# A change to a kernel

A Trainium2 kernel in raw Bass. Each change is traced through the code before it is run; then its result is given, and at the end why.

## The kernel

This version passes the check below. Parts that the changes do not touch are left out, as marked.

~~~python
from contextlib import ExitStack
import numpy as np
import concourse.bass as bass
from concourse import mybir
F32 = mybir.dt.float32
BF16 = mybir.dt.bfloat16
F32R = mybir.dt.float32r
I32 = mybir.dt.int32
ALU = mybir.AluOpType
ACT = mybir.ActivationFunctionType
AX = mybir.AxisListType
P = 128
B, S, D = 4, 256, 128
CTX = 256
T = B * S
NT = T // P
TPB = S // P
# ... lines 18 to 23 left out
        self.engine, self.semaphore, self.count = engine, semaphore, 0
    def then(self, instruction):
        self.count += 1
        instruction.then_inc(self.semaphore, 1)
        self.engine.wait_ge(self.semaphore, self.count)
class Count:
    def __init__(self, semaphore, base):
        self.semaphore, self.base = semaphore, base
    def at(self, n):
        return self.semaphore, self.base + n
class Norm:
    def __init__(self, k, name, turns=True):
# ... lines 36 to 38 left out
        self.ready = k.sem(f"{name}_ready")
# ... lines 40 to 42 left out
    def statistics(self, dve, chain, n, src, eps, rms, h, places=None, twice=False):
# ... lines 44 to 63 left out
    def half(self, dve, chain, n, src, dst, eps, h):
# ... lines 65 to 67 left out
        for t in range(h * NT // 2, (h + 1) * NT // 2):
            dve.tensor_scalar(dst[:, t, :], src[:, t, :], k.mean_var[:, t, 0:1], k.rstd[:, t:t + 1],
                              ALU.subtract, ALU.mult).then_inc(self.ready, 1)
# ... lines 71 to 76 left out
    def vector(self, dve, chain, n, src, dst, eps, rms=False, twice=False, between=None):
# ... lines 78 to 82 left out
        for t in range(NT):
# ... lines 84 to 90 left out
            ins.then_inc(self.ready, 1)
# ... lines 92 to 99 left out
    def tensor(self, pe, n, src, banks=(6, 7)):
        k = self.k
        for t in range(NT):
            pe.wait_ge(self.ready, NT * n + t + 1)
# ... lines 104 to 112 left out
def packed_attention(k, name, number, NH, HD, key_tiles, masked, eps, W, ahead=None, split=None):
    NHG = NH // 4
    R_MASK = 96
    R_MAX = R_MASK + (1 if masked else 0)
    ROWS = R_MAX + 3
    NK = key_tiles * P
    STEPS = NHG * key_tiles
# ... lines 120 to 137 stand in the diff
    qp = [k.carve(BF16, T) for _ in range(3)]
    kp = [k.carve(BF16, T) for _ in range(3)]
    k.carve_back(mark)
    PT = [k.carve(F32, 4 * S) for _ in range(2)]
    OT = k.carve(F32, NHG, T)
# ... lines 143 to 145 left out
    if masked:
        k.carve_from(WORK - 5 * T // 2)
        c32 = k.carve(F32, T)
        cp = [k.carve(BF16, T) for _ in range(3)]
    q_dram, k_dram = k.q_dram[number], k.k_dram[number]
# ... lines 151 to 157 stand in the diff
    biased = count("biased", 4 if masked else 0)
    part = count("part", 8)
    rest = count("rest", 8)
    c_part = count("c_part", 2 if masked else 0)
# ... lines 162 to 175 stand in the diff
    av_out = count("av_out", B * NHG)
    den_psum = count("den_psum", 1)
    den_ready = count("den_ready", 1)
    wide_ready = count("wide_ready", NT)
# ... lines 180 to 183 left out
    def first_of(m):
        return 4 * (m // 2) + m % 2 + 1
    def last_of(m):
        return first_of(m) + 2
    def piece(m):
# ... lines 189 to 194 stand in the diff
            ahead.pe_ends(pe)
        k.norm.tensor(pe, use, k.xn)
        pe.wait_ge(k.weights[name], 16)
        if masked:
            pe.wait_ge(k.ctxT_ready, 4)
        for h in range(2):
            cols = slice(h * HALF, (h + 1) * HALF)
            if masked:
                for c in range(2):
                    ins = pe.matmul(bank[2 + h][:, :], W("k")[:, c, :], k.ctxT[:, c, cols], start=c == 0, stop=c == 1)
                ins.then_inc(k_psum.semaphore, 1)
        for h in range(2):
            cols = slice(h * HALF, (h + 1) * HALF)
            pe.wait_ge(k.norm.T_ready, 2 * use + h + 1)
# ... lines 209 to 221 stand in the diff
                    for c in range(2):
                        ins = pe.matmul(bank[7][:, t * P:(t + 1) * P], k.ctxT[:, c, tt * P:(tt + 1) * P],
                                        W("v")[:, c, :], start=c == 0, stop=c == 1)
                else:
                    ins = pe.matmul(bank[7][:, t * P:(t + 1) * P], k.xnT[:, tt * P:(tt + 1) * P], W("v"),
                                    start=True, stop=True)
            ins.then_inc(v_psum.semaphore, 1)
        def first_pass(b, n):
            g = b * NG1 + n
            if g >= 2:
                pe.wait_ge(*p1_max.at(g - 1))
# ... lines 233 to 240 stand in the diff
            hg, kt = s // key_tiles, s % key_tiles
            if g >= 2:
# ... lines 243 to 250 stand in the diff
            for t in range(b * TPB, (b + 1) * TPB):
                first = S + (t * NHG + hg) * 4
                ins = pe.matmul(bank[6][:, first:first + 4], OT[:, hg, t * P:(t + 1) * P], W("pick"),
                                start=True, stop=True)
            if b == B - 1 and hg == NHG - 1:
                ins.then_inc(den_psum.semaphore, 1)
        def weighted_values(b, s):
            g = b * STEPS + s
            hg, kt = s // key_tiles, s % key_tiles
            pe.wait_ge(*p2_exp.at(g + 1))
            if s == 0:
                pe.wait_ge(*v_sb.at(b + 1))
            if kt == 0 and g >= 1:
                denominators(*divmod(b * NHG + hg - 1, NHG))
            for j in range(4):
                ins = pe.matmul(bank[6][SLOT * j:SLOT * (j + 1), 0:S], VA[b % 2][:, kt, 4 * hg + j, :],
# ... lines 267 to 302 stand in the diff
            if t >= 3:
                pe.wait_ge(*normed.at(t - 2))
            for hg in range(NHG):
                ins = pe.matmul(bank[1 + t % 3][:, hg * P:(hg + 1) * P], RX[t % 2][:, hg * P:(hg + 1) * P],
                                k.ident[:, :], start=True, stop=True)
# ... lines 308 to 324 left out
    def scalar(act):
        k.norm.scalar(act, use, k.xnT)
        for pair in range(2):
            for m in (2 * pair, 2 * pair + 1):
                src, f32, parts, cols = piece(m)
                if masked:
                    act.wait_ge(*biased.at(m + 1))
                    src = f32[:, cols]
                else:
                    act.wait_ge(*(k_psum, q_psum)[m % 2].at(PIECES[m][1] + 1))
                act.activation(parts[0][:, cols], src, ACT.Copy).then_inc(part.semaphore, 1)
            for m in (2 * pair, 2 * pair + 1):
# ... lines 337 to 366 stand in the diff
                act.wait_ge(*bc_psum.at(t - 1))
            act.activation(RX[t % 2].rearrange("p (h s) -> p h s", h=NH),
                           R[:, t, :].unsqueeze(2).broadcast_to([P, NH, SLOT]), ACT.Copy).then_inc(wide_ready.semaphore, 1)
    def gpsimd(pool):
        if not masked:
            pool.wait_ge(k.x_tiles, NT * (number - 1))
        def chained(ins):
            k.pool_count += 1
# ... lines 375 to 397 stand in the diff
        pool.wait_ge(k.pool_chain, k.pool_count)
# ... lines 399 to 404 stand in the diff
            return dram.rearrange("(h i d) t -> i h d t", h=NH, i=3)[i]
        def rows_of(dram, first, n, b):
            return dram.rearrange("(h r) t -> r h t", h=NH)[first * HD:(first + n) * HD, :, b * S:(b + 1) * S]
        def store_half(h):
            dram = {"k": k_dram, "q": q_dram}
            for i in range(3):
                for m in (2 * h, 2 * h + 1):
                    if i < 2:
                        sp.wait_ge(*part.at((first_of, last_of)[i](m)))
                    else:
                        sp.wait_ge(*rest.at(last_of(m)))
                    parts, cols = piece(m)[2:]
                    sp.dma_start(by_part(dram[PIECES[m][0]], i)[:, :, cols], parts[i][:, cols])\
                        .then_inc(stored.semaphore, 16)
# ... lines 419 to 448 stand in the diff
        if not masked:
            sp.wait_ge(*fill_done.at(1))
            for share in range(SHARES):
                load_context(0, share)
        store_half(0)
        load(0, 0)
# ... lines 455 to 492 stand in the diff
            for m in range(4):
                src, f32, parts, cols = piece(m)
                dve.wait_ge(*(k_psum, q_psum)[m % 2].at(PIECES[m][1] + 1))
                dve.scalar_tensor_tensor(out=f32[:, cols], in0=src, scalar=W(("bk", "bq")[m % 2]),
                                         in1=k.mask_bc[:, cols], op0=ALU.add, op1=ALU.mult).then_inc(biased.semaphore, 1)
        for pair in range(2):
            for m in (2 * pair, 2 * pair + 1):
                src, f32, parts, cols = piece(m)
                dve.wait_ge(*part.at(first_of(m)))
                dve.tensor_tensor(f32[:, cols], f32[:, cols] if masked else src, parts[0][:, cols], ALU.subtract)\
                    .then_inc(rest.semaphore, 1)
            for m in (2 * pair, 2 * pair + 1):
                src, f32, parts, cols = piece(m)
# ... lines 506 to 522 stand in the diff
            src = bank[7][:, 0:TPB * P].rearrange("p (t h d) -> p t h d", t=TPB, h=NH)
            if masked:
                tmp = vtmp[:, 0:TPB * P].rearrange("p (t n) -> p t n", t=TPB)
                chain.then(dve.tensor_tensor(tmp, bank[7][:, 0:TPB * P].rearrange("p (t n) -> p t n", t=TPB),
                                             W("bv").unsqueeze(1).broadcast_to([P, TPB, P]), ALU.add))
# ... lines 528 to 539 left out
            ins.then_inc(v_sb.semaphore, 1)
        def row_maxima(b, n):
            g = b * NG1 + n
            t, h0 = n % TPB, n // TPB * HPG
# ... lines 544 to 582 stand in the diff
                dve.wait_ge(*out_psum.at(t - 1))
            dve.tensor_tensor(OTn[t % 2], OT[:, :, t * P:(t + 1) * P],
                              bank[1 + t % 3][:, 0:NHG * P].rearrange("p (g n) -> p g n", g=NHG), ALU.mult)\
# ... lines 586 to 590 left out
    def take_output(dve, b, hg):
        dve.wait_ge(*av_done.at(STEPS * b + (hg + 1) * key_tiles))
        dve.tensor_copy(OT[:, hg, b * S:(b + 1) * S], k.bank[6][:, 0:S]).then_inc(av_out.semaphore, 1)
# ... lines 594 to 600 left out
def dense_experts(k, name, number, E, W, routing):
    ROUNDS = 4 if routing else 1
    FT = 4
    ITEMS = 2 * E
    TPH = NT // 2
# ... lines 606 to 616 left out
    def count(what, total):
        return k.count(f"experts_{what}", total)
# ... lines 619 to 637 left out
        bank = k.bank
# ... lines 639 to 704 left out
    def scalar(act):
        bank = k.bank
# ... lines 707 to 715 left out
        def take_half(r, h):
            act.wait_ge(*turned.at(2 * (r - 1) + h + 1))
            act.activation(k.xnT[:, h * HALF:(h + 1) * HALF], bank[6 + h], ACT.Copy).then_inc(T_ready.semaphore, 1)
        for r in range(ROUNDS):
# ... lines 720 to 730 left out
            act.activation(th, m2, ACT.Tanh, scale=0.5).then_inc(tanh_ready.semaphore, 1)
# ... lines 732 to 736 left out
    def vector(dve, chain):
        bank = k.bank
# ... lines 739 to 744 left out
        for r in range(ROUNDS):
# ... lines 746 to 769 left out
            for i in range(ITEMS):
# ... lines 771 to 774 left out
                if i == 2:
                    dve.wait_ge(*combined.at(g))
                    for h in range(2):
                        dve.wait_ge(*b2_psum.at(2 * r + h + 1))
                        part = acc[:, h * TPH:(h + 1) * TPH, :]
# ... lines 780 to 803 left out
def routed_rounds(k, name, number, E, W, ahead):
# ... lines 805 to 807 left out
    ITEMS = TURNS * E
    TPH = NT // 2
# ... lines 810 to 826 left out
    def count(what, total):
        return k.count(f"experts_{what}", total)
# ... lines 829 to 854 left out
    def tensor(pe):
        bank = k.bank
# ... lines 857 to 901 left out
        def rows_of(h, dst):
            pe.wait_ge(*combined.at(ITEMS - E * (1 - h)))
            for t in range(TPH):
                at = h * HALF + t * P
                ins = pe.transpose(dst[:, t * P:(t + 1) * P], curT[:, at:at + P], k.ident[:, :])
            ins.then_inc(rows_psum.semaphore, 1)
# ... lines 908 to 932 left out
        bank = k.bank
# ... lines 934 to 966 left out
        for part, words in ((cwT[0:LOW, :], T), (choose[0:LOW + E, :], E * P)):
# ... lines 968 to 990 left out
        bank = k.bank
# ... lines 992 to 1067 left out
    def gpsimd(pool):
        k.norm.gpsimd(pool, use)
        pool.wait_ge(*zeros.at(2))
        for part in rows_of_parts:
            rows = choose[part, :].rearrange("p (e n) -> p e n", e=E)
# ... lines 1073 to 1099 left out
def gated_attention(k, name, number, W):
    NH, E = 8, 8
    HD = P
    GROUPS = NT * 2 * NH
    scale = float(HD) ** -0.5
# ... lines 1105 to 1112 left out
    PR, PT = (k.region["C"][:, i * B * TPB * S:(i + 1) * B * TPB * S].rearrange("p (b t n) -> p b t n", b=B, t=TPB)
# ... lines 1114 to 1118 left out
    free_d, at = k.region["D"], RING * HALF_E * P
    scaled = [free_d[:, i * HALF_E * P:(i + 1) * HALF_E * P].rearrange("p (e n) -> p e n", e=HALF_E) for i in range(RING)]
    rest = [free_d[:, at + i * P:at + (i + 1) * P] for i in range(2)]
    n1, n2, tp = (k.carve(F32, NT, NH) for _ in range(3))
    og = [k.carve(F32, NT, E) for _ in range(2)]
    den, NM, rec = k.carve(F32, 2, NT), k.carve(F32, NT), k.carve(F32, NT)
# ... lines 1125 to 1166 left out
        bank = k.bank
# ... lines 1168 to 1231 left out
    def scalar(act):
        bank = k.bank
# ... lines 1234 to 1247 left out
        def scale_products(n, scalars):
# ... lines 1249 to 1251 left out
            for e in range(HALF_E):
                ins = act.activation(scaled[n % RING][:, e, :], bank[2 * (n % 2)][:, e * P:(e + 1) * P], ACT.Copy,
                                     scale=scalars[:, n % NT, e:e + 1])
# ... lines 1255 to 1305 left out
        bank = k.bank
# ... lines 1307 to 1434 left out
        self.k, self.W = k, W
# ... lines 1436 to 1442 left out
        self.before = k.carve(F32, TPB)
# ... lines 1444 to 1462 left out
        self.z_ready = k.sem("patch_z_ready")
# ... lines 1464 to 1483 left out
    def pool_rstd(self, pool):
        self.k.norm_ctx.gpsimd(pool, 0, self.k.ctx_work)
# ... lines 1486 to 1490 left out
        bank = self.k.bank
# ... lines 1492 to 1497 left out
    def dve_hits(self, dve, chain):
        dve.wait_ge(self.consts, 1)
        dve.wait_ge(self.ends_psum, 1)
        chain.then(dve.tensor_scalar(self.ends.rearrange("p (b t) -> p t b", t=TPB),
                                     self.k.bank[4][:, 0:NT].rearrange("p (t b) -> p t b", t=TPB), 1.0, None, ALU.subtract))
        chain.then(dve.tensor_scalar(self.wrap, self.ends, 0.0, float(S), ALU.is_lt, ALU.mult))
        chain.then(dve.tensor_tensor(self.ends, self.ends, self.wrap, ALU.add))
        for t in range(NT):
            ins = dve.tensor_scalar(self.hit[:, t, :], self.column, self.ends[:, t:t + 1], None, ALU.is_equal)
        ins.then_inc(self.hit_ready, 1)
    def pe_counts(self, pe):
        pe.wait_ge(self.hit_ready, 1)
        for b in range(B):
            for t in range(TPB):
                for j in range(TPB):
                    ins = pe.matmul(self.k.bank[5][:, b * TPB + t:b * TPB + t + 1],
                                    self.hit[:, b * TPB + j, t * P:(t + 1) * P], self.ones16[:, 0:1],
                                    start=j == 0, stop=j == TPB - 1)
        ins.then_inc(self.count_psum, 1)
    def dve_bounds(self, dve):
        dve.wait_ge(self.count_psum, 1)
        dve.tensor_scalar(self.bound, self.k.bank[5][:, 0:NT], 1.0, None, ALU.min).then_inc(self.bound_ready, 1)
    def pe_plugs(self, pe):
        pe.wait_ge(self.bound_ready, 1)
        for b in range(B):
            for t in range(TPB):
                ins = pe.matmul(self.k.bank[4 + b // 2][:, (b % 2) * S:(b % 2 + 1) * S],
                                self.bound[:, b * TPB + t:b * TPB + t + 1].broadcast_to([P, P]), self.upto16[:, t, :],
                                start=t == 0, stop=t == TPB - 1)
        ins.then_inc(self.plug_psum, 1)
    def act_decays(self, act):
        act.wait_ge(self.plug_psum, 1)
        flat = [self.decay[j].rearrange("p b s -> p (b s)").rearrange("p (a n) -> p a n", a=2) for j in range(TPB)]
        for j in range(TPB):
            act.activation(flat[j], self.k.pair(4), ACT.Relu, bias=self.before[:, j:j + 1]).then_inc(self.gap_ready, 1)
        for j in range(TPB):
            act.wait_ge(self.gap_ready, j + 1)
            act.activation(self.decay[j], self.decay[j], ACT.Exp, scale=-DT).then_inc(self.decay_ready, 1)
    def dve_statistics(self, dve, chain):
        dve.wait_ge(self.k.ctx_loaded, 16)
        for h in range(2):
            self.k.norm_ctx.statistics(dve, chain, 0, self.k.ctx_sb, 1e-5, True, h, self.k.ctx_work)
    def dve_rows(self, dve, chain):
        k = self.k
        rstd = k.ctx_work["rstd"]
        dve.wait_ge(k.weights["l2x"], 16)
        dve.wait_ge(k.norm_ctx.rstd_ready, 2)
        chain.then(dve.tensor_scalar(rstd, rstd, KEEP, None, ALU.mult))
        for t in range(NT):
            ins = dve.scalar_tensor_tensor(out=self.u[:, t, :], in0=k.ctx_sb[:, t, 0:D], scalar=rstd[:, t:t + 1],
                                           in1=self.W("g_init"), op0=ALU.mult, op1=ALU.mult)
        ins.then_inc(self.u_ready, 1)
    def dve_keep(self, dve):
        for j in range(TPB):
            dve.wait_ge(self.decay_ready, j + 1)
            flat = self.decay[j].rearrange("p b s -> p (b s)").rearrange("p (a n) -> p a n", a=2)
            dve.scalar_tensor_tensor(out=flat, in0=self.k.pair(4), scalar=self.least[:, j:j + 1], in1=flat,
                                     op0=ALU.is_ge, op1=ALU.mult).then_inc(self.kept, 1)
    def pe_sums(self, pe):
        pe.wait_ge(self.kept, TPB)
        pe.wait_ge(self.u_ready, 1)
        for t in range(NT):
            b = t // TPB
            for j in range(TPB):
                ins = pe.matmul(self.k.bank[4 + t // 4][:, (t % 4) * P:(t % 4 + 1) * P],
                                self.decay[j][:, b, (t % TPB) * P:(t % TPB + 1) * P], self.u[:, b * TPB + j, :],
                                start=j == 0, stop=j == TPB - 1)
            if t % 4 == 3:
                ins.then_inc(self.sums_psum, 1)
    def dve_take(self, dve):
        for h in range(2):
            dve.wait_ge(self.sums_psum, h + 1)
            dve.tensor_tensor(self.z[:, 4 * h:4 * h + 4, :], self.k.bank[4 + h].rearrange("p (t d) -> p t d", t=4),
                              self.W("b").unsqueeze(1).broadcast_to([P, 4, P]), ALU.add).then_inc(self.z_ready, 1)
# ... lines 1572 to 1612 left out
def null_key_attention(k, name, number, W):
    PAIRS, DH = 8, 64
    NK = S + 1
    ITEMS = 2 * B
# ... lines 1617 to 1624 left out
    scale = float(DH) ** -0.5
# ... lines 1626 to 1628 left out
    PR = [k.carve(F32, TPB, NK) for _ in range(4)]
    PT = [k.carve(F32, TPB, S) for _ in range(4)]
# ... lines 1631 to 1644 left out
    NM, den, rec = (k.carve(F32, 4, TPB) for _ in range(3))
# ... lines 1646 to 1669 left out
        bank = k.bank
# ... lines 1671 to 1763 left out
        bank = k.bank
# ... lines 1765 to 1803 left out
    def vector(dve, chain):
        bank = k.bank
# ... lines 1806 to 1841 left out
        for g in range(0, ITEMS * PAIRS, 2):
            more = g + 2 < ITEMS * PAIRS
# ... lines 1844 to 1858 left out
        rows = k.pair(6).rearrange("p a (t d) -> p (a t) d", t=4)
# ... lines 1860 to 1903 left out
def sparse_experts(k, name, number, W):
# ... lines 1905 to 1908 left out
    PAIRS = E // 2
# ... lines 1910 to 1922 left out
    ident = k.late("ident_now", F32R, P)
# ... lines 1924 to 1936 left out
    at = 3 * NT * E
    maxima, top, place, slot, wide_slot, total, gate, fits = (free_x[:, at + i * NT:at + (i + 1) * NT] for i in range(8))
# ... lines 1939 to 1979 left out
    def made(c):
        return 2 * (c % 2)
    def tensor(pe):
        bank = k.bank
# ... lines 1984 to 2081 left out
        bank = k.bank
# ... lines 2083 to 2091 left out
        for g, (first, end) in enumerate(groups):
# ... lines 2093 to 2123 left out
    def vector(dve, chain):
        bank = k.bank
# ... lines 2126 to 2158 left out
        def rows_of(c):
            if c >= RING:
                dve.wait_ge(*back_done.at(c - RING + 1))
            for s in range(c * CHUNK, (c + 1) * CHUNK):
                dve.tensor_scalar(from_slot[:, s % (RING * CHUNK), :], slots_wide, slot_id[:, s:s + 1], None, ALU.is_equal)\
                    .then_inc(from_slot_ready, 1)
# ... lines 2165 to 2211 left out
def build(nc, dram, out, last_stage=8):
    with ExitStack() as ctx:
# ... lines 2214 to 2218 left out
        ahead = PatchAhead(k, k.weight_views("l2x", L2X), AHEAD_AT)
# ... lines 2220 to 2241 left out
        def _(pe):
# ... lines 2243 to 2245 left out
        def _(act):
# ... lines 2247 to 2249 left out
        def _(dve):
            chain = Chain(dve, k.sem("vector_chain"))
# ... lines 2252 to 2254 left out
        def _(pool):
# ... lines 2256 to 2258 left out
        def _(sp):
# ... lines 2260 to 2264 left out
class Kit:
    def __init__(self, nc, ctx, dram):
        self.nc, self.ctx, self.dram = nc, ctx, dram
# ... lines 2268 to 2272 left out
        self.ctxT = sb("ctxT", [P, 2, T])
        self.ident = sb("ident", [P, P])
# ... lines 2275 to 2290 left out
        self.work = self.work_extent.enter_context(nc.sbuf_tensor("front_work", [P, WORK], F32))
        self.psum = ctx.enter_context(nc.psum_tensor("psum", [P, 8, HALF], F32))
        self.bank = [self.psum[:, i, :] for i in range(8)]
        self.at = 0
        self.counts = {}
        self.c_stored = self.sem("c_stored")
        self.q_dram = {n: dram["scratch"](f"q_parts{n}") for n in (0, 2)}
        self.k_dram = {n: dram["scratch"](f"k_parts{n}") for n in (0, 2)}
        self.c_dram = dram["scratch"]("ctx_parts")
# ... lines 2300 to 2318 left out
    def count(self, name, total):
        if name not in self.counts:
            self.counts[name] = [self.sem(name), 0]
        semaphore, base = self.counts[name]
        self.counts[name][1] += total
        return Count(semaphore, base)
    def pair(self, i):
        return self.psum[:, i:i + 2, :]
    def carve(self, dtype, *shape):
        size = int(np.prod(shape))
        words = size if dtype != BF16 else size // 2
        flat = self.work[:, self.at:self.at + words]
        self.at += words
        assert self.at <= WORK, (self.at, WORK)
        if dtype != F32:
            flat = flat.bitcast(dtype)
        names = [f"a{i}" for i in range(len(shape))]
        if len(shape) == 1:
            return flat
        return flat.rearrange(f"p ({' '.join(names)}) -> p {' '.join(names)}", **dict(zip(names, shape)))
# ... lines 2339 to 2341 left out
        self.at = mark
    def carve_from(self, start):
        self.at = start
# ... lines 2345 to 2350 left out
        self.work = self.work_extent.enter_context(self.nc.sbuf_tensor("rounds_work", [P, WORK - REGION_B - parts], F32))
    def open_later(self):
        self.work_extent.close()
        self.split_extent.close()
        self.region["A"] = self.ctx.enter_context(self.nc.sbuf_tensor("region_a", [P, 8192], F32))
# ... lines 2356 to 2358 left out
    def open_gated(self):
        self.work_extent.close()
        self.region["B"] = self.work_extent.enter_context(self.nc.sbuf_tensor("region_b", [P, REGION_B], F32))
# ... lines 2362 to 2367 left out
    def open_null(self):
        self.work_extent.close()
        self.region["B"] = self.work_extent.enter_context(self.nc.sbuf_tensor("region_b_last", [P, REGION_B], F32))
# ... lines 2371 to 2381 left out
    def loads_of(self, name):
        return 16 * (len(TERMS) + (3 + 1 if name == "l0x" else 3 + 3))
    def weight_views(self, name, layout, *more):
        region, at = WEIGHTS[name]
        views = {}
        if more:
            rest = self.weight_views(*more)
# ... lines 2389 to 2398 left out
    def load_weights(self, engine, dram, name):
        region, at = WEIGHTS[name]
        src = dram[name]
# ... lines 2402 to 2408 stand in the diff
PARTS = 5120
WORK = REGION_B + 18090
WEIGHTS = {"l0x": ("D", 0), "l0f": ("C", 0), "l1x": ("D", 1290), "l1f": ("D", 2320), "l1v": ("A", 0), "l1o": ("B", 0), "l2x": ("E", 0),
# ... lines 2412 to 2425 left out
def load_and_prepare(k, dram):
# ... lines 2427 to 2442 left out
    def gpsimd(pool):
        pool.memset(k.minus_half[:, :], -0.5)
        pool.memset(k.ident[:, :], 0.0).then_inc(k.pool_chain, 1)
# ... lines 2446 to 2453 left out
    def sync(sp):
        sp.dma_start(k.x[:, :, :], dram["x"]).then_inc(k.x_loaded, 16)
        sp.dma_start(k.ctx_sb[:, :, :], dram["ctx"]).then_inc(k.ctx_loaded, 16)
        sp.dma_start(k.mask_bc[:, :], dram["mask"].partition_broadcast(P)).then_inc(k.mask_loaded, 16)
        sp.dma_start(k.mask_col[:, :], dram["mask_col"]).then_inc(k.mask_loaded, 16)
        sp.dma_start(k.lens[:, :], dram["lens"]).then_inc(k.mask_loaded, 16)
# ... lines 2460 to 2462 left out
    def load_later(sp, names):
        for name in names:
            k.load_weights(sp, dram, name)
    k.load_later = load_later
# ... lines 2467 to 2485 left out
def rows(v):
# ... lines 2487 to 2528 left out
def kernel(**inputs):
# ... lines 2530 to 2539 left out
    dram, fed = {}, {}
    for name, a in arrays.items():
        fed[f"in_{name}"] = a
        dram[name] = nc.dram_tensor(f"in_{name}", a.shape, mybir.dt.from_np(a.dtype), kind="ExternalInput").ap()
    dram["scratch"] = lambda name: nc.dram_tensor(name, (3 * P, T), BF16, kind="Internal").ap()
# ... lines 2545 to 2548 left out
~~~

## The check

Each version is built for the chip and then run in the instruction-level simulator with its race detector on. The run must end, and the outputs must be finite and agree with the reference within bounds. A version can fail by a data race, a semaphore race, a deadlock, NaN or inf, wrong values, a read of memory that it has not written, or a refusal by the build. The simulator fills memory that was never written with NaN and refuses most reads of bytes that still belong to an earlier tile.

## Change 1, to the kernel above

~~~diff
--- before.py
+++ after.py
@@ -120,18 +120,26 @@
     NG1 = TPB * NH * NK // HALF
     HPG = HALF // NK
     PER = NG1 // STEPS
-    LAG = STEPS if masked else 2
+    UNITS = 2
+    HGU = NHG // UNITS
+    SU = STEPS // UNITS
+    GU = NG1 // UNITS
+    LAG = SU + (3 if masked else 4)
+    ALL = B * STEPS
+    BUFS = B if masked else 2
     SHARES = 1 if masked else 2
+    HPU = NH // UNITS
     HPS = NH // SHARES
     scale = float(HD) ** -0.5
+    VALUES_AT = 5 if masked else LAG - 1
     assert PER * STEPS == NG1 and NH * HD == D and len(TERMS) * HD <= R_MASK
     k.carve_from(0)
-    QS = [k.carve(BF16, NH, S) for _ in range(2)]
-    KS = [k.carve(BF16, NH, NK) for _ in range(2)]
+    QS = [k.carve(BF16, NH, S) for _ in range(BUFS)]
+    KS = [k.carve(BF16, NH, NK) for _ in range(BUFS)]
     VA = [k.carve(F32, key_tiles, NH, SLOT) for _ in range(2)]
     NM = k.carve(F32, B, NH, TPB)
-    NMr = k.carve(F32, P)
-    NMp = [k.carve(BF16, P) for _ in range(3)]
+    NMr = [k.carve(F32, P) for _ in range(2)]
+    NMp = [[k.carve(BF16, P) for _ in range(3)] for _ in range(2)]
     vtmp = k.carve(F32, HALF)
     mark = k.carve_mark()
     q32, k32 = k.carve(F32, T), k.carve(F32, T)
@@ -151,7 +159,7 @@
     use = k.norm_use[number]
     def count(what, total):
         return k.count(f"packed_{what}", total)
-    fill_done = count("fill_done", 2)
+    fill_done = count("fill_done", BUFS + 1 if masked else 2)
     q_psum = count("q_psum", 2)
     k_psum = count("k_psum", 2)
     v_psum = count("v_psum", B)
@@ -162,14 +170,17 @@
     c_rest = count("c_rest", 2 if masked else 0)
     stored = count("stored", 16 * 12)
     c_stored = k.c_stored
-    loaded = [[count(f"loaded{i}{j}", 2 * k.loads_of(name)) for j in range(SHARES)] for i in range(2)]
+    if masked:
+        loaded = [[count(f"loaded{i % 2}{i // 2}", k.loads_of(name))] for i in range(BUFS)]
+    else:
+        loaded = [[count(f"loaded{i}{j}", 2 * k.loads_of(name)) for j in range(SHARES)] for i in range(BUFS)]
     v_sb = count("v_sb", B)
     p1_psum = count("p1_psum", B * NG1)
     p1_max = count("p1_max", B * NG1)
-    nm_psum = count("nm_psum", B)
-    nm_part = count("nm_part", 2 * B)
-    nm_rest = count("nm_rest", 2 * B)
-    nm_loaded = count("nm_loaded", 48 * B)
+    nm_psum = count("nm_psum", UNITS * B)
+    nm_part = count("nm_part", 2 * UNITS * B)
+    nm_rest = count("nm_rest", 2 * UNITS * B)
+    nm_loaded = [count(f"nm_loaded{i}", 48 * UNITS * B // 2) for i in range(2)]
     p2_psum = count("p2_psum", B * STEPS)
     p2_exp = count("p2_exp", B * STEPS)
     av_done = count("av_done", B * STEPS)
@@ -189,6 +200,10 @@
         what, h = PIECES[m]
         cols = slice(h * HALF, (h + 1) * HALF)
         return (k.bank[2 + h], k32, kp, cols) if what == "k" else (k.bank[h], q32, qp, cols)
+    unit_rows = slice(0, TPB * HPU)
+    def unit_of(v):
+        b, w = divmod(v, UNITS)
+        return b, slice(w * HPU, (w + 1) * HPU), k.bank[7][unit_rows, 2 * P:3 * P]
     def tensor(pe):
         bank = k.bank
         if masked:
@@ -209,13 +224,8 @@
             if not masked:
                 pe.matmul(bank[2 + h][:, :], W("k"), k.xnT[:, cols], start=True, stop=True).then_inc(k_psum.semaphore, 1)
             pe.matmul(bank[h][:, :], W("q"), k.xnT[:, cols], start=True, stop=True).then_inc(q_psum.semaphore, 1)
-        if masked:
-            ahead.pe_counts(pe)
-            ahead.pe_plugs(pe)
         def values(b):
-            if b >= 1:
-                pe.wait_ge(*v_sb.at(b))
-                pe.wait_ge(*nm_rest.at(2 * b))
+            pe.wait_ge(*nm_rest.at(2 * ((VALUES_AT + b * STEPS) // SU) - 1))
             for t in range(TPB):
                 tt = b * TPB + t
                 if masked:
@@ -233,8 +243,8 @@
             t, h0 = n % TPB, n // TPB * HPG
             for j in range(HPG):
                 ins = pe.matmul(bank[g % 2][:, j * NK:(j + 1) * NK],
-                                QS[b % 2][0:R_MAX, h0 + j, t * P:(t + 1) * P],
-                                KS[b % 2][0:R_MAX, h0 + j, :], start=True, stop=True)
+                                QS[b % BUFS][0:R_MAX, h0 + j, t * P:(t + 1) * P],
+                                KS[b % BUFS][0:R_MAX, h0 + j, :], start=True, stop=True)
             ins.then_inc(p1_psum.semaphore, 1)
         def second_pass(b, s):
             g = b * STEPS + s
@@ -243,8 +253,8 @@
                 pe.wait_ge(*p2_exp.at(g - 1))
             for j in range(4):
                 ins = pe.matmul(bank[2 + 2 * (g % 2) + j // 2][:, (j % 2) * S:(j % 2 + 1) * S],
-                                KS[b % 2][0:ROWS, 4 * hg + j, kt * P:(kt + 1) * P],
-                                QS[b % 2][0:ROWS, 4 * hg + j, :], start=True, stop=True)
+                                KS[b % BUFS][0:ROWS, 4 * hg + j, kt * P:(kt + 1) * P],
+                                QS[b % BUFS][0:ROWS, 4 * hg + j, :], start=True, stop=True)
             ins.then_inc(p2_psum.semaphore, 1)
         def denominators(b, hg):
             pe.wait_ge(*av_out.at(b * NHG + hg + 1))
@@ -267,36 +277,47 @@
                                 PT[g % 2][:, j * S:(j + 1) * S], start=kt == 0, stop=kt == key_tiles - 1,
                                 tile_position=(0, SLOT * j))
             ins.then_inc(av_done.semaphore, 1)
-        for b in range(B + 1):
-            for u in range(STEPS + LAG):
-                if u < STEPS and b < B:
-                    if b == 0 and u == 0:
-                        pe.wait_ge(*rest.at(first_of(3)))
-                        pe.wait_ge(*part.at(first_of(3)))
-                    if u % (STEPS // SHARES) == 0:
-                        pe.wait_ge(*loaded[b % 2][u // (STEPS // SHARES)].at(k.loads_of(name) * (b // 2 + 1)))
-                    for i in range(PER):
-                        first_pass(b, PER * u + i)
-                if u == LAG - 1 and b < B:
-                    values(b)
-                if u >= LAG and b > 0:
-                    s = u - LAG
-                    if s == 0:
-                        pe.wait_ge(*nm_loaded.at(48 * b))
-                        if masked and b == 1:
-                            pe.wait_ge(ahead.z_ready, 2)
-                    second_pass(b - 1, s)
-                    if s > 0:
-                        weighted_values(b - 1, s - 1)
-                if u == STEPS and b < B:
-                    pe.wait_ge(*p1_max.at(NG1 * (b + 1)))
-                    pe.wait_ge(*v_sb.at(b + 1))
-                    pe.transpose(bank[7][0:TPB * NH, 0:P], NM[:, b, :, :].rearrange("p h t -> p (h t)"),
-                                 k.ident[:, :]).then_inc(nm_psum.semaphore, 1)
-                    if masked and b == 0:
-                        ahead.pe_sums(pe)
-            if b > 0:
-                weighted_values(b - 1, STEPS - 1)
+        def turn_maxima(v):
+            b, heads, place = unit_of(v)
+            pe.wait_ge(*p1_max.at(GU * (v + 1)))
+            if v >= 1:
+                pe.wait_ge(*nm_rest.at(2 * v - 1))
+            made = ((v + 1) * SU - VALUES_AT - 1) // STEPS + 1
+            if made > 0:
+                pe.wait_ge(*v_sb.at(made))
+            pe.transpose(place, NM[:, b, heads, :].rearrange("p h t -> p (h t)"), k.ident[:, :])\
+                .then_inc(nm_psum.semaphore, 1)
+        if masked:
+            pe.wait_ge(*biased.at(4))
+        else:
+            pe.wait_ge(*rest.at(first_of(3)))
+            pe.wait_ge(*part.at(first_of(3)))
+        for i in range(ALL + LAG + 1):
+            s = i - LAG
+            if i < ALL:
+                b, u = divmod(i, STEPS)
+                if u % (STEPS // SHARES) == 0:
+                    pe.wait_ge(*loaded[b % BUFS][u // (STEPS // SHARES)].at(k.loads_of(name) * (b // BUFS + 1)))
+                for n in range(PER * u, PER * (u + 1)):
+                    first_pass(b, n)
+            if masked and i == 0:
+                ahead.pe_counts(pe)
+            if i % SU == 0 and 0 < i <= ALL:
+                turn_maxima(i // SU - 1)
+            if masked and i == 1:
+                ahead.pe_plugs(pe)
+            if masked and i == 3:
+                ahead.pe_sums(pe)
+            if 0 <= s < ALL:
+                if s % SU == 0:
+                    pe.wait_ge(*nm_loaded[s // SU % 2].at(48 * (s // SU // 2 + 1)))
+                if masked and s == 1:
+                    pe.wait_ge(ahead.z_ready, 2)
+                second_pass(*divmod(s, STEPS))
+            if s >= 1:
+                weighted_values(*divmod(s - 1, STEPS))
+            if i % STEPS == VALUES_AT % STEPS and VALUES_AT <= i < ALL + VALUES_AT:
+                values((i - VALUES_AT) // STEPS)
         denominators(B - 1, NHG - 1)
         def spread(t):
             pe.wait_ge(*wide_ready.at(t + 1))
@@ -337,30 +358,42 @@
                 src, f32, parts, cols = piece(m)
                 act.wait_ge(*rest.at(first_of(m)))
                 act.activation(parts[1][:, cols], f32[:, cols], ACT.Copy).then_inc(part.semaphore, 1)
+        def context_part(n):
+            if n > 0:
+                act.wait_ge(*c_rest.at(1))
+            act.activation(cp[n], c32 if n else k.ctxT[:, 0, :], ACT.Copy).then_inc(c_part.semaphore, 1)
         if masked:
-            act.activation(cp[0], k.ctxT[:, 0, :], ACT.Copy).then_inc(c_part.semaphore, 1)
-            act.wait_ge(*c_rest.at(1))
-            act.activation(cp[1], c32, ACT.Copy).then_inc(c_part.semaphore, 1)
-            ahead.act_decays(act)
-        act.wait_ge(*fill_done.at(2))
-        rows = slice(0, TPB * NH)
-        for b in range(B + 1):
-            for u in range(STEPS + LAG):
-                if u >= LAG and b > 0:
-                    g = (b - 1) * STEPS + u - LAG
-                    act.wait_ge(*p2_psum.at(g + 1))
-                    if g >= 2:
-                        act.wait_ge(*av_done.at(g - 1))
-                    act.activation(PT[g % 2].rearrange("p (a n) -> p a n", a=2), k.pair(2 + 2 * (g % 2)),
-                                   ACT.Exp, scale=scale).then_inc(p2_exp.semaphore, 1)
-                if u == STEPS and b < B:
-                    act.wait_ge(*nm_psum.at(b + 1))
-                    if b >= 1:
-                        act.wait_ge(*nm_loaded.at(48 * b))
-                    act.activation(NMp[0][rows, :], k.bank[7][rows, 0:P], ACT.Copy).then_inc(nm_part.semaphore, 1)
-                if u == STEPS + 1 and b < B:
-                    act.wait_ge(*nm_rest.at(2 * b + 1))
-                    act.activation(NMp[1][rows, :], NMr[rows, :], ACT.Copy).then_inc(nm_part.semaphore, 1)
+            act.wait_ge(*stored.at(16 * 12))
+        for i in range(ALL + LAG + 1):
+            s = i - LAG
+            if 0 <= s < ALL:
+                act.wait_ge(*p2_psum.at(s + 1))
+                if s >= 2:
+                    act.wait_ge(*av_done.at(s - 1))
+                act.activation(PT[s % 2].rearrange("p (a n) -> p a n", a=2), k.pair(2 + 2 * (s % 2)),
+                               ACT.Exp, scale=scale).then_inc(p2_exp.semaphore, 1)
+            if masked and s > 0 and s % key_tiles == 0:
+                hg = s // key_tiles
+                act.wait_ge(*av_done.at(hg * key_tiles))
+                act.activation(OT[:, (hg - 1) % NHG, (hg - 1) // NHG * S:((hg - 1) // NHG + 1) * S], k.bank[6][:, 0:S],
+                               ACT.Copy).then_inc(av_out.semaphore, 1)
+            if i % SU == 0 and 0 < i <= ALL:
+                v = i // SU - 1
+                act.wait_ge(*nm_psum.at(v + 1))
+                if v >= 2:
+                    act.wait_ge(*nm_loaded[v % 2].at(48 * (v // 2)))
+                act.activation(NMp[v % 2][0][unit_rows, :], unit_of(v)[2], ACT.Copy).then_inc(nm_part.semaphore, 1)
+            if i % SU == 1 and SU < i <= ALL + 1:
+                v = i // SU - 1
+                act.wait_ge(*nm_rest.at(2 * v + 1))
+                act.activation(NMp[v % 2][1][unit_rows, :], NMr[v % 2][unit_rows, :], ACT.Copy)\
+                    .then_inc(nm_part.semaphore, 1)
+            if masked and i == 1:
+                ahead.act_decays(act)
+            if masked and i == 2 * STEPS:
+                context_part(0)
+            if masked and i == 3 * STEPS:
+                context_part(1)
         act.wait_ge(*den_ready.at(1))
         for t in range(NT):
             if t >= 2:
@@ -375,23 +408,25 @@
             ins.then_inc(k.pool_chain, 1)
             pool.wait_ge(k.pool_chain, k.pool_count)
         def fill_queries(i):
-            chained(pool.memset(QS[i][:, :, :], 0.0))
             if masked:
-                chained(pool.memset(QS[i][R_MASK:R_MASK + 1, :, :], 1.0))
+                chained(pool.memset(QS[i][:, :, :], 1.0))
+            else:
+                chained(pool.memset(QS[i][:, :, :], 0.0))
         if masked:
             ahead.pool_consts(pool)
             fill_queries(0)
             k.norm.gpsimd(pool, use)
-            ahead.pool_rstd(pool)
             k.prepare_mask(pool)
-            fill_queries(1)
-            pool.memset(KS[0][:, :, :], 1.0).then_inc(fill_done.semaphore, 1)
+            for i in range(BUFS):
+                if i > 0:
+                    fill_queries(i)
+                pool.memset(KS[i][:, :, :], 1.0).then_inc(fill_done.semaphore, 1)
         else:
             fill_queries(0)
             fill_queries(1)
             pool.memset(KS[0][:, :, :], 1.0).then_inc(fill_done.semaphore, 1)
             k.norm.gpsimd(pool, use)
-        pool.memset(KS[1][:, :, :], 1.0)
+            pool.memset(KS[1][:, :, :], 1.0)
         for i in range(2):
             pool.memset(VA[i][:, :, :, :], 0.0).then_inc(k.pool_chain, 1)
             k.pool_count += 1
@@ -399,6 +434,8 @@
         pool.memset(VA[0][:, :, :, HD], 1.0)
         pool.memset(VA[1][:, :, :, HD], 1.0).then_inc(fill_done.semaphore, 1)
         if masked:
+            ahead.pool_rstd(pool)
+            pool.wait_ge(*rest.at(8))
             split.gpsimd(pool)
     def sync(sp):
         def by_part(dram, i):
@@ -419,30 +456,29 @@
         def load_keys(dram, b, first, share):
             at, heads = 0, slice(share * HPS, (share + 1) * HPS)
             for n in (3, 2, 1):
-                sp.dma_start(KS[b % 2][at * HD:(at + n) * HD, heads, first:first + S], rows_of(dram, 0, n, b)[:, heads, :])\
-                    .then_inc(loaded[b % 2][share].semaphore, 16)
+                sp.dma_start(KS[b % BUFS][at * HD:(at + n) * HD, heads, first:first + S], rows_of(dram, 0, n, b)[:, heads, :])\
+                    .then_inc(loaded[b % BUFS][share].semaphore, 16)
                 at += n
         def load_context(b, share):
             sp.wait_ge(c_stored, 16 * 3)
             load_keys(k.c_dram, b, 0, share)
         def load(b, share):
             heads = slice(share * HPS, (share + 1) * HPS)
-            done = loaded[b % 2][share].semaphore
+            done = loaded[b % BUFS][share].semaphore
             if b == 0:
                 sp.wait_ge(*stored.at(16 * 6))
-                sp.wait_ge(*fill_done.at(1))
-            if b == 1:
-                sp.wait_ge(*fill_done.at(2))
             if b == 2:
                 sp.wait_ge(*stored.at(16 * 12))
-            if b >= 2:
+            if b < BUFS:
+                sp.wait_ge(*fill_done.at(b + 1))
+            else:
                 sp.wait_ge(*p2_psum.at(STEPS * (b - 2) + STEPS // SHARES * (share + 1)))
             load_keys(k_dram, b, NK - S, share)
             for r, (i, _) in enumerate(TERMS):
-                sp.dma_start(QS[b % 2][r * HD:(r + 1) * HD, heads, :], rows_of(q_dram, i, 1, b)[:, heads, :])\
+                sp.dma_start(QS[b % BUFS][r * HD:(r + 1) * HD, heads, :], rows_of(q_dram, i, 1, b)[:, heads, :])\
                     .then_inc(done, 16)
             if masked:
-                sp.dma_start(KS[b % 2][R_MASK:R_MASK + 1, :, :],
+                sp.dma_start(KS[b % BUFS][R_MASK:R_MASK + 1, :, :],
                              k.mask_bias[0:1, b * S:(b + 1) * S].unsqueeze(1).broadcast_to([1, NH, S])).then_inc(done, 16)
             elif b > 0:
                 load_context(b, share)
@@ -455,38 +491,33 @@
         store_half(1)
         for share in range(1, SHARES):
             load(0, share)
-        for share in range(SHARES):
-            load(1, share)
+        for b in range(1, BUFS):
+            for share in range(SHARES):
+                load(b, share)
+        for v in range(UNITS * B):
+            b, heads, _ = unit_of(v)
+            if BUFS <= b + 1 < B and b > 0:
+                load(b + 1, v % UNITS)
+            for i in range(3):
+                if i < 2:
+                    sp.wait_ge(*nm_part.at(2 * v + i + 1))
+                else:
+                    sp.wait_ge(*nm_rest.at(2 * v + 2))
+                sp.dma_start(QS[b % BUFS][R_MAX + i:R_MAX + i + 1, heads, :].rearrange("p h (t n) -> p (h t) n", t=TPB),
+                             NMp[v % 2][i][unit_rows, :]).then_inc(nm_loaded[v % 2].semaphore, 16)
+            if not masked and v == UNITS:
+                k.load_later(sp, ("l1v",))
         if masked:
             for i, ready in enumerate((c_part.at(1), c_part.at(2), c_rest.at(2))):
                 sp.wait_ge(*ready)
                 sp.dma_start(k.c_dram.rearrange("(h i d) t -> i h d t", h=16, i=3)[i], cp[i]).then_inc(c_stored, 16)
-        for b in range(B):
-            more = 1 <= b < B - 1
-            if more:
-                for share in range(SHARES - 1):
-                    load(b + 1, share)
-            for i in range(3):
-                if i < 2:
-                    sp.wait_ge(*nm_part.at(2 * b + i + 1))
-                else:
-                    sp.wait_ge(*nm_rest.at(2 * b + 2))
-                sp.dma_start(QS[b % 2][R_MAX + i:R_MAX + i + 1, :, :].rearrange("p h (t n) -> p (h t) n", t=TPB),
-                             NMp[i][0:TPB * NH, :]).then_inc(nm_loaded.semaphore, 16)
-            if more:
-                load(b + 1, SHARES - 1)
-            if not masked and b == 1:
-                k.load_later(sp, ("l1v",))
         if masked:
             k.load_later(sp, ("l1x", "l1f", "l2f_small"))
     def vector(dve, chain):
         def between(dve, chain):
             ahead.dve_lens(dve, chain)
-            ahead.dve_statistics(dve, chain)
         k.norm.vector(dve, chain, use, k.x, k.xn, eps, between=between if masked else None)
         bank = k.bank
-        if masked:
-            ahead.dve_hits(dve, chain)
         dve.wait_ge(k.weights[name], 16)
         if masked:
             dve.wait_ge(k.mask_ready, 1)
@@ -506,17 +537,17 @@
                 dve.wait_ge(*part.at(last_of(m)))
                 dve.tensor_tensor(parts[2][:, cols], f32[:, cols], parts[1][:, cols], ALU.subtract)\
                     .then_inc(rest.semaphore, 1)
-            if masked and pair == 0:
-                ahead.dve_bounds(dve)
         if masked:
-            dve.wait_ge(*c_part.at(1))
-            dve.tensor_tensor(c32, k.ctxT[:, 0, :], cp[0], ALU.subtract).then_inc(c_rest.semaphore, 1)
-            dve.wait_ge(*c_part.at(2))
-            dve.tensor_tensor(cp[2], c32, cp[1], ALU.subtract).then_inc(c_rest.semaphore, 1)
-            ahead.dve_rows(dve, chain)
-        dve.wait_ge(*fill_done.at(2))
+            ahead.dve_hits(dve, chain)
+            ahead.dve_statistics(dve, chain)
+        def context_rest(n):
+            dve.wait_ge(*c_part.at(n + 1))
+            dve.tensor_tensor(cp[2] if n else c32, c32 if n else k.ctxT[:, 0, :], cp[n], ALU.subtract)\
+                .then_inc(c_rest.semaphore, 1)
         def values(b):
             dve.wait_ge(*v_psum.at(b + 1))
+            if b == 0:
+                dve.wait_ge(*fill_done.at(BUFS + 1 if masked else 2))
             if b >= 2:
                 dve.wait_ge(*av_done.at(STEPS * (b - 1)))
             dst = VA[b % 2][:, key_tiles - TPB:key_tiles, :, 0:HD]
@@ -544,39 +575,47 @@
             dve.wait_ge(*p1_psum.at(g + 1))
             dve.tensor_reduce(NM[:, b, h0:h0 + HPG, t], bank[g % 2][:, :].rearrange("p (j n) -> p j n", j=HPG),
                               AX.X, ALU.max, negate=True).then_inc(p1_max.semaphore, 1)
-        rows = slice(0, TPB * NH)
-        for b in range(B + 1):
-            for u in range(STEPS + LAG):
-                if u < STEPS and b < B:
-                    for i in range(PER):
-                        row_maxima(b, PER * u + i)
-                if u == LAG - 1 and b < B:
-                    values(b)
-                    if masked and b == 0:
-                        ahead.dve_keep(dve)
-                s = u - LAG
-                if b > 0 and s > 0 and s % key_tiles == 0:
-                    take_output(dve, b - 1, s // key_tiles - 1)
-                if u == STEPS and b < B:
-                    dve.wait_ge(*nm_part.at(2 * b + 1))
-                    dve.tensor_tensor(NMr[rows, :], bank[7][rows, 0:P], NMp[0][rows, :], ALU.subtract)\
-                        .then_inc(nm_rest.semaphore, 1)
-                if u == STEPS + 1 and b < B:
-                    dve.wait_ge(*nm_part.at(2 * b + 2))
-                    if b >= 1:
-                        dve.wait_ge(*nm_loaded.at(48 * b))
-                    dve.tensor_tensor(NMp[2][rows, :], NMr[rows, :], NMp[1][rows, :], ALU.subtract)\
-                        .then_inc(nm_rest.semaphore, 1)
-                    if masked and b == 0:
-                        ahead.dve_take(dve)
-            if b > 0:
-                take_output(dve, b - 1, NHG - 1)
+        for i in range(ALL + LAG + 1):
+            s = i - LAG
+            if i < ALL:
+                b, u = divmod(i, STEPS)
+                for n in range(PER * u, PER * (u + 1)):
+                    row_maxima(b, n)
+            if masked and i == 0:
+                ahead.dve_bounds(dve)
+                ahead.dve_rows(dve, chain)
+            if i % SU == 0 and 0 < i <= ALL:
+                v = i // SU - 1
+                dve.wait_ge(*nm_part.at(2 * v + 1))
+                dve.tensor_tensor(NMr[v % 2][unit_rows, :], unit_of(v)[2], NMp[v % 2][0][unit_rows, :], ALU.subtract)\
+                    .then_inc(nm_rest.semaphore, 1)
+            if i % SU == 1 and SU < i <= ALL + 1:
+                v = i // SU - 1
+                dve.wait_ge(*nm_part.at(2 * v + 2))
+                if v >= 2:
+                    dve.wait_ge(*nm_loaded[v % 2].at(48 * (v // 2)))
+                dve.tensor_tensor(NMp[v % 2][2][unit_rows, :], NMr[v % 2][unit_rows, :], NMp[v % 2][1][unit_rows, :],
+                                  ALU.subtract).then_inc(nm_rest.semaphore, 1)
+            if masked and i == 2:
+                ahead.dve_keep(dve)
+            if masked and i == 4:
+                ahead.dve_take(dve)
+            if not masked and s > 0 and s % key_tiles == 0:
+                take_output(dve, *divmod(s // key_tiles - 1, NHG))
+            if i % STEPS == VALUES_AT % STEPS and VALUES_AT <= i < ALL + VALUES_AT:
+                values((i - VALUES_AT) // STEPS)
+            if masked and i == 2 * STEPS:
+                context_rest(0)
+            if masked and i == 3 * STEPS:
+                context_rest(1)
+            if i == ALL + 1:
+                chain.then(dve.tensor_tensor(k.x[:, :, :], k.x[:, :, :], W("bo").unsqueeze(1).broadcast_to([P, NT, P]),
+                                             ALU.add))
         dve.wait_ge(*den_psum.at(1))
         dve.reciprocal(R.rearrange("p t h -> p (t h)"), bank[6][:, S:S + NT * NH]).then_inc(den_ready.semaphore, 1)
         def add_output(t):
             dve.wait_ge(*out_psum.at(t + 1))
             dve.tensor_tensor(k.x[:, t, :], k.x[:, t, :], bank[4 + t % 4][:, 0:P], ALU.add).then_inc(k.x_tiles, 1)
-        chain.then(dve.tensor_tensor(k.x[:, :, :], k.x[:, :, :], W("bo").unsqueeze(1).broadcast_to([P, NT, P]), ALU.add))
         for t in range(NT):
             dve.wait_ge(*bc_psum.at(t + 1))
             if t >= 2:
@@ -2402,7 +2441,7 @@
         engine.dma_start(self.region[region][:, at:at + src.shape[1]], src)\
             .then_inc(self.weights[name.removesuffix("_small")], 16)
 REGION_B = 8192
-AHEAD_AT = 12800
+AHEAD_AT = 16200
 SPLIT = 4096
 NULL_PARTS = 4 * 1024 + 4 * 4 * 258
 GATED_PARTS = 10 * 1024
~~~

### Trace

1. The hunks in order.
   - Constants: UNITS, SU, GU, LAG, BUFS, VALUES_AT. QS and KS get BUFS copies; NMr and NMp are doubled.
   - Counts: fill_done, loaded, nm_part, nm_rest, and nm_loaded as a pair.
   - unit_of: places in bank 7, columns 2P:3P.
   - PE: flat loop over i, turn_maxima, the ahead matmuls moved.
   - ACT: flat loop. If masked it also copies bank 6 to OT and makes cp.
   - Pool: ones in QS, four fills, pool_rstd later, a wait on rest 8.
   - SP: loads up front, NM rows per unit, context stores last.
   - DVE: flat loop, `bo` addition earlier.
   - AHEAD_AT goes from 12800 to 16200.

2. Sizes. `h=16` belongs to the context parts that the unmasked call reads, so there NH=16, HD=8, key_tiles=4. This gives STEPS=16, SU=8, LAG=12, VALUES_AT=11, ALL=64. The masked key width is S, so key_tiles=2. Its NH is not printed. NH=16 would put OT's end at 17344 words in the passing code, over AHEAD_AT 12800, so NH=8, HD=16 fits. Then STEPS=4, PER=2, SU=2, GU=4, LAG=5, ALL=16, HPU=4, BUFS=4.

3. Space, masked, in words: QS 4096, KS 4096, VA 1024, NM 64, NMr 256, NMp 384, vtmp 512. The mark is 10432. q32, k32, qp and kp end at 15552; PT and OT end at 14528. Users of the lines left out (R, RX, OTn) add about 1088 if carved in sequence, ending at 15616, below 16200. Unmasked: 4096+8192+4096+128+256+384+512=17664, plus PT 2048 and OT 4096 is 23808, plus about 2176 is 25984, under WORK=26282. In bytes that is 103936 against 105128. The extent of PatchAhead's carving is left out; 16200 to c32 at 23722 leaves 7522 words.

4. Counts. Masked `loaded{i % 2}{i // 2}` names 00, 10, 01, 11, each adding one `loads_of` = 16*(6+4), matching 3 key, 6 query and 1 mask DMA. The unmasked call starts from that base on the same four names. fill_done: four KS memsets plus the VA one make 5. nm_loaded: four units times 48 is 192 = 48*2*4/2. All agree.

5. Fills, masked. Do ones in QS leave wrong rows? Six terms of 16 rows overwrite 0..95, row 96 must be 1, and rows 97..99 are written by the NM DMAs before the second pass. The first pass reads 0:97. KS rows 97..99 stay 1. For each buffer QS[i] is chained before `pool.memset(KS[i]...)` increments, and load(b) waits `fill_done.at(b + 1)`. Closed.

6. Bank 7, masked. turn_maxima(v) runs at i=2,4,...,16 and values(b) at i=5,9,13,17. values(0) waits nm_rest 2*(5//2)-1=3, the first subtraction of v=1, which follows ACT's read through nm_part. At v=2 (i=6) `made`=(6-6)//4+1=1, so v_sb 1 is awaited. At v=1 it is (4-6)//4+1=0. values(1) at i=9 follows the turn at i=8, which awaited v_sb 1. The last, i=17, follows the turn at i=16 with made=3. Unmasked: values at 11, 27, 43, 59; values(0) waits nm_rest 1, values(1) waits 5; the turn at 16 waits v_sb 1. ACT and DVE never hold bank 7 unordered.

7. Banks 0 to 3. The masked first pass waits `biased.at(4)`. The only masked readers of the projections in these banks are the four DVE operations that increment biased, since ACT takes `src = f32[:, cols]`. Unmasked keeps both old waits. Closed.

8. Banks 4 and 5. Odd steps use them, the first being s=1 at i=6. pe_counts is at i=0, pe_plugs at i=1, pe_sums at i=3, dve_take at i=4. `if masked and s == 1: pe.wait_ge(ahead.z_ready, 2)` stands before second_pass(1). s=0 uses banks 2 and 3. ACT's relu read comes before DVE's keep through decay_ready; PE's sums wait on kept. Closed.

9. Does the ahead chain cycle? PE i=0 waits hit_ready, from DVE before its loop. DVE i=0 does row maxima 0 and 1, then bounds (from pe_counts), then rows, which need Pool's rstd; Pool needs the DVE statistics done before the loop. PE i=1 plugs, ACT i=1 decays. DVE i=2 waits nm_part 1, which ACT gives at i=2 after the decays, then keeps. PE turn_maxima(0) needs p1_max 4, given at DVE i=1. PE i=3 sums. No cycle.

10. NM rows, masked. SP issues loads 1 to 3 first; they wait only on stores and fills. PE i=5 waits nm_loaded[0] 48, fed by v=0, whose nm_rest 2 arrives at DVE i=3. ACT at v=2 waits 48 before rewriting NMp[0], so no later increment of that semaphore can help meet 48. NMr[0] is rewritten only after nm_part 5, issued after ACT's earlier read. Values(0) at PE i=5 and DVE i=5 stand after second_pass(0), which depends on neither.

11. Unmasked reloads. load(2,0) comes before v=2's rows and waits p2_psum 8, reached at i=19 with v=0 rows only. load(2,1) waits 16 (i=27), before PE needs it at i=40. load(3,0) waits 24 (i=35) and load(3,1) waits 32 (i=43), before i=48 and 56. Heads 0..7 are read by s=0..7, so 8 is enough. The v=4 rows are needed at s=32, i=44, and made at i=40 and 41. No cycle.

12. Does OT overwrite qp or kp before the stores finish? Masked: ACT waits `stored.at(16 * 12)` first. Unmasked: batch 0's OT columns lie on half 0, covered by the store count 6 that load(0) awaits. Batch 1's lie on half 1, first written at s=20, i=32, after av_done 20. PE issues that weighted_values after waiting at i=32 for batch 2, whose load waits stored 12. Closed.

13. VA and fills. ACT and DVE lose their early fill_done waits. DVE's values(0) waits for the final count before writing VA, and PE reads VA after v_sb. Values(2) waits av_done 4 masked, given at i=9 before i=13; unmasked 16, given at i=28 before i=43.

14. Bank 6. The masked copy by ACT at even s waits av_done(s), from weighted_values(s-1), which needs only an exp issued earlier. denominators waits av_out before touching bank 6. The final s=16 copy gets av_done 16 at PE i=21, and both loops include i=21. DVE reads after den_psum.

15. Context parts: ACT i=8 gives c_part 1, DVE i=8 the rest, ACT i=12 waits it, DVE i=12 ends. SP stores after all units. Whoever reuses cp later is left out. The `bo` addition at i=ALL+1 is chained on DVE before any add_output; the printed attention loops hold no other reader of k.x.

16. Nothing printed fails. The riskiest new access is unmasked OT for batch 1 over stored parts, closed by the batch 2 `loaded` wait at i=32. What remains is the unseen layout behind AHEAD_AT and the late context parts. The forecast is a pass.

Verdict before the run: it passes the check (chance of passing: 77 in 100).

### Result

The version failed with a data race.

~~~text
RaceCondition: Single-core race (core 0)
WRITE(rounds_work) without proper synchronization with prior op READ(front_work) that updates c_stored to 48, but this WRITE only waited on c_stored >= 0. The prior op is SDMA packets on HWDGE queue of SP (qSPDynamicHW) engines 0,1,2,3,4,5,6,7,8,9,10,11,12,13,14,15 (#86 on engine 0).
Prior Instruction I-14412 :  SP DMACopy wait:S[packed_c_rest]>=2 out=[dt.bfloat16@ctx_parts_set+16384:[[24576, 16], [1024, 8], [1, 1024]]] in=[dt.bfloat16@front_work_set+51540:[[52564, 128], [1, 1], [1, 1024]]] queue=qSPDynamicHW mode=Copy oob_is_err=True cce_op=AluOpType.bypass single_packet=False ant_dge_precooked=False  update:S[c_stored]+=16
Current Instruction I-9764 : DVE TensorTensor wait:S[experts_logits_psum]>=1 out=[dt.float32@rounds_work_set+6144:[[6314, 128], [1, 16]]] in=[dt.float32@psum_set+3072:[[4096, 128], [1, 16]], dt.float32@region_c_set+4112:[[4352, 128], [0, 4], [1, 4]]] op=AluOpType.add  update:S[vector_chain]++1
~~~

## Trying a fix

The prior line is SP's third context store: bfloat16 offset 51540 is word 25770, the start of `cp[2]`. The current line is a DVE addition, in the experts, into `rounds_work`, which likely reuses the tail of `front_work`. DVE knows only `c_stored` >= 0. Change 1 set this off by moving the context stores behind all NM transfers. Formerly, NM rows followed them on the same queue, and the PE's `nm_loaded` wait likely established that the stores' reads were over. Now no waited transfer of the masked attention follows them; `c_rest` orders only the making of `cp`. The masked call must wait for all three stores, 48, before its space is reused. On DVE before `reciprocal`, the wait also reaches ACT through `den_ready` and PE through `wide_ready`, while the late stores stay.

~~~diff
--- before.py
+++ after.py
@@ -613,4 +613,6 @@
                                              ALU.add))
         dve.wait_ge(*den_psum.at(1))
+        if masked:
+            dve.wait_ge(c_stored, 16 * 3)
         dve.reciprocal(R.rearrange("p t h -> p (t h)"), bank[6][:, S:S + NT * NH]).then_inc(den_ready.semaphore, 1)
         def add_output(t):
~~~

At 48 all three reads of `cp` are finished, so DVE's later writes are ordered, and ACT's follow `den_ready`. No cycle arises: SP needs the NM parts and `c_rest` 2, all made before this wait, and no store depends on `den_ready`. No count or space changes. The remaining risk is a left-out writer on Pool or SP with no path from DVE, or a second fault behind the first, such as the layout after AHEAD_AT. Chance of passing: 80 in 100.

The patched version passed the check.

The pass confirms that waiting for all three stores ends this race and leaves nothing else that the check refuses; the patched version was not run on a chip. It cures the fault and adds little order: DVE's `reciprocal`, and through `den_ready` ACT's widening, now come after all three stores. The reuse of `front_work` by `rounds_work` rests on left-out lines, as the cause's "likely" admits.

## Why change 1 failed

The deciding rule, from the Trainium skill's DMA page, is that only the full completion count shows that a DMA's data has all landed. Where no wait stands between the two, another DMA's count can stand in for a read only if that DMA was issued later, and does so if it uses every ring that the read uses: within one queue of one engine, a later packet's write comes after an earlier packet's read.

That was the old cover. The stores stood before every row DMA, and PE waited `nm_loaded` up to 192. Those row DMAs moved 16 rows, so by the same page they likely used all 16 engines, and their counts followed the stores' reads on each of them. After the change the masked call's `nm_loaded` counts all belong to DMAs issued before the stores.

A chip has the same unordered pair and could store corrupted context parts, though timing may hide it.

The trace in hindsight. Step 15 reached the place and let it go: "SP stores after all units. Whoever reuses cp later is left out." It did not ask which wait ended the stores' reads before that reuse.

Printed code showed enough to doubt that one was left. `carve_from(WORK - 5 * T // 2)` puts `cp` at the end of `front_work`, and `self.work` is later reopened as `rounds_work`. The diff moves the stores behind the DMAs that `nm_loaded` counts, and the only printed wait on `c_stored` is SP's own in `load_context`, for the unmasked call. Listing the waits that cover the moved DMAs would have shown that no printed one does.

Step 16 then ranked the OT reuse as the riskiest access and mentioned the late context parts only as a remainder. The space figures in step 3, including c32 at word 23722, agree with the offset in the message. The patched version leaves the late stores where the change put them and supplies only the missing wait.

To carry over. When a DMA that reads scratch is moved behind the last DMAs whose completion others wait for, find which wait now covers its read before the scratch extent is reused. If later DMAs are the only cover, count their engines too.
